# A change to a kernel

A Trainium2 kernel in Tile for eight cores. Each change is traced through the code before it is run; then its result is given, and at the end why.

## The reference

~~~python
import numpy as np
import jax
import jax.numpy as jnp
def _softmax(x, axis=-1):
    return jax.nn.softmax(x, axis=axis)
def _gelu(x):
    return jax.nn.gelu(x, approximate=True)
def _silu(x):
    return jax.nn.silu(x)
def _sigmoid(x):
    return jax.nn.sigmoid(x)
def _layernorm(x, axis=-1, eps=1e-05):
    m = jnp.mean(x, axis=axis, keepdims=True)
    v = jnp.var(x, axis=axis, keepdims=True)
    return (x - m) / jnp.sqrt(v + eps)
def _scatter_add(tgt, idx, src, axis=0):
    return tgt.at[idx].add(src)
def _segment_sum(src, seg, n):
    return jax.ops.segment_sum(src, seg, n)
kernel_name = 'mk_prb_d1_jaxref_r8_b21353'
def setup_float32(seed: int=0):
    np.random.seed(seed)
    _w = jnp.asarray
    def _L0_attn_setup():
        import jax, jax.numpy as jnp
        import numpy as np
        import math
        N_EMBED = 256
        N_HEAD = 16
        HEAD_DIM = N_EMBED // N_HEAD // 2
        LAYER = 2
        LAMBDA_INIT = 0.8 - 0.6 * math.exp(-0.3 * (LAYER - 1))
        B, T = (2, 256)
        EPS = 1e-05
        def _causal_sdpa(q, k, v):
            Tq = q.shape[2]
            scale = 1.0 / math.sqrt(q.shape[-1])
            scores = jnp.einsum('bhqd,bhkd->bhqk', q, k) * scale
            mask = jnp.tril(jnp.ones((Tq, Tq), dtype=bool))
            scores = jnp.where(mask, scores, -jnp.inf)
            probs = jax.nn.softmax(scores, axis=-1)
            return jnp.einsum('bhqk,bhkv->bhqv', probs, v)
        key = jax.random.key(0)
        ks = jax.random.split(key, 7)
        s = 1.0 / math.sqrt(N_EMBED)
        return {'x': jax.random.normal(ks[0], (B, T, N_EMBED), dtype=jnp.float32), 'Wqkv': jax.random.normal(ks[1], (N_EMBED, 3 * N_EMBED), dtype=jnp.float32) * s, 'Wproj': jax.random.normal(ks[2], (N_EMBED, N_EMBED), dtype=jnp.float32) * s, 'lambda_q1': jax.random.normal(ks[3], (HEAD_DIM,), dtype=jnp.float32) * 0.1, 'lambda_k1': jax.random.normal(ks[4], (HEAD_DIM,), dtype=jnp.float32) * 0.1, 'lambda_q2': jax.random.normal(ks[5], (HEAD_DIM,), dtype=jnp.float32) * 0.1, 'lambda_k2': jax.random.normal(ks[6], (HEAD_DIM,), dtype=jnp.float32) * 0.1}
    _L0_attn_in = _L0_attn_setup()
    def _L0_ffn_setup():
        import jax, jax.numpy as jnp
        import numpy as np
        BF16 = jnp.bfloat16
        E4M3 = jnp.float8_e4m3fn
        FEATURES = 256
        HIDDEN = 1024
        B, S = (4, 256)
        def _qdot(x, w, out_dtype=BF16):
            return jnp.dot(x.astype(E4M3), w.astype(E4M3), preferred_element_type=out_dtype)
        key = jax.random.key(0)
        k1, k2, k3 = jax.random.split(key, 3)
        x = jax.random.normal(k1, (B, S, FEATURES), dtype=BF16)
        w_gating = jax.random.normal(k2, (2, FEATURES, HIDDEN), dtype=jnp.float32) / np.sqrt(FEATURES)
        w_linear = jax.random.normal(k3, (HIDDEN, FEATURES), dtype=jnp.float32) / np.sqrt(HIDDEN)
        return {'x': x, 'w_gating': w_gating, 'w_linear': w_linear}
    _L0_ffn_in = _L0_ffn_setup()
    _d = {'L0_attn_x': _L0_attn_in['x'], 'L0_attn_Wqkv': _L0_attn_in['Wqkv'], 'L0_attn_Wproj': _L0_attn_in['Wproj'], 'L0_attn_lambda_q1': _L0_attn_in['lambda_q1'], 'L0_attn_lambda_k1': _L0_attn_in['lambda_k1'], 'L0_attn_lambda_q2': _L0_attn_in['lambda_q2'], 'L0_attn_lambda_k2': _L0_attn_in['lambda_k2'], 'L0_ffn_w_gating': _L0_ffn_in['w_gating'], 'L0_ffn_w_linear': _L0_ffn_in['w_linear']}
    _x0 = _d['L0_attn_x']
    _d['L0_attn_x'] = jax.random.normal(jax.random.fold_in(jax.random.key(0), 1), (1, 1024, 256), dtype=_x0.dtype)
    del _x0
    return _d
def reference_float32(L0_attn_x, L0_attn_Wqkv, L0_attn_Wproj, L0_attn_lambda_q1, L0_attn_lambda_k1, L0_attn_lambda_q2, L0_attn_lambda_k2, L0_ffn_w_gating, L0_ffn_w_linear):
    def _L0_attn_ref(x, Wqkv, Wproj, lambda_q1, lambda_k1, lambda_q2, lambda_k2):
        import jax, jax.numpy as jnp
        import numpy as np
        import math
        N_EMBED = 256
        N_HEAD = 16
        HEAD_DIM = N_EMBED // N_HEAD // 2
        LAYER = 2
        LAMBDA_INIT = 0.8 - 0.6 * math.exp(-0.3 * (LAYER - 1))
        B, T = (2, 256)
        EPS = 1e-05
        def _causal_sdpa(q, k, v):
            Tq = q.shape[2]
            scale = 1.0 / math.sqrt(q.shape[-1])
            scores = jnp.einsum('bhqd,bhkd->bhqk', q, k) * scale
            mask = jnp.tril(jnp.ones((Tq, Tq), dtype=bool))
            scores = jnp.where(mask, scores, -jnp.inf)
            probs = jax.nn.softmax(scores, axis=-1)
            return jnp.einsum('bhqk,bhkv->bhqv', probs, v)
        Bx, Tx, Cfull = x.shape
        C = Cfull // 2
        qkv = x @ Wqkv
        q1, k1, q2, k2, v = jnp.split(qkv, [C, 2 * C, 3 * C, 4 * C], axis=-1)
        def heads(t, d):
            return t.reshape(Bx, Tx, N_HEAD, d).transpose(0, 2, 1, 3)
        q1, k1, q2, k2 = (heads(t, HEAD_DIM) for t in (q1, k1, q2, k2))
        v = heads(v, 2 * HEAD_DIM)
        lam = jnp.exp(jnp.dot(lambda_q1, lambda_k1)) - jnp.exp(jnp.dot(lambda_q2, lambda_k2)) + LAMBDA_INIT
        A1 = _causal_sdpa(q1, k1, v)
        A2 = _causal_sdpa(q2, k2, v)
        diff = A1 - lam * A2
        rms = jnp.sqrt(jnp.mean(diff * diff, axis=-1, keepdims=True) + EPS)
        diff = diff / rms
        diff = (1.0 - LAMBDA_INIT) * diff
        out = diff.transpose(0, 2, 1, 3).reshape(Bx, Tx, Cfull)
        return out @ Wproj
    def _L0_ffn_ref(x, w_gating, w_linear):
        import jax, jax.numpy as jnp
        import numpy as np
        BF16 = jnp.bfloat16
        E4M3 = jnp.float8_e4m3fn
        FEATURES = 256
        HIDDEN = 1024
        B, S = (4, 256)
        def _qdot(x, w, out_dtype=BF16):
            return jnp.dot(x.astype(E4M3), w.astype(E4M3), preferred_element_type=out_dtype)
        ff_gate = _qdot(x, w_gating[0])
        gate_value = jax.nn.gelu(ff_gate)
        ff1 = _qdot(x, w_gating[1])
        activations = gate_value * ff1
        outputs = _qdot(activations, w_linear)
        return outputs
    x = L0_attn_x
    xn = _layernorm(x, axis=-1)
    x = x + _L0_attn_ref(xn, L0_attn_Wqkv, L0_attn_Wproj, L0_attn_lambda_q1, L0_attn_lambda_k1, L0_attn_lambda_q2, L0_attn_lambda_k2) + _L0_ffn_ref(xn, L0_ffn_w_gating, L0_ffn_w_linear)
    return x
_drawn_inputs = setup_float32
def setup_float32(seed=0):
    import zlib
    import numpy as np
    out = dict(_drawn_inputs(seed))
    spreads = {}
    factors = {'L0_attn_lambda_k1': 41.885, 'L0_attn_lambda_q2': 6.881, 'L0_attn_lambda_k2': 4.014}
    for name, (base, spread) in spreads.items():
        noise = np.random.default_rng([zlib.crc32(name.encode()), seed]).standard_normal(out[name].shape)
        drawn = base * np.exp(spread * noise) if base else spread * noise
        out[name] = jnp.asarray(drawn.astype(out[name].dtype))
    for name, factor in factors.items():
        out[name] = (out[name] * factor).astype(out[name].dtype)
    return out
def setup_inputs():
    return {k: jnp.asarray(v).astype(jnp.bfloat16) for k, v in setup_float32(0).items()}
def reference(**inputs):
    out = reference_float32(**{k: v.astype(jnp.float32) for k, v in inputs.items()})
    return jax.tree.map(lambda v: v.astype(jnp.bfloat16), out)
~~~

## The kernel

This version passes the check below.

~~~python
import math
import concourse.bass as bass
from concourse import mybir
BF = mybir.dt.bfloat16
F32 = mybir.dt.float32
U16 = mybir.dt.uint16
U32 = mybir.dt.uint32
ACT = mybir.ActivationFunctionType
OP = mybir.AluOpType
AX = mybir.AxisListType
LAMBDA_INIT = 0.8 - 0.6 * math.exp(-0.3 * (2 - 1))
EPS = 1e-5
ALL8 = ("core_a", "core_b", "hbm")
C_GELU = math.sqrt(2.0 / math.pi)
TMIN = 2.0 ** -6
SC = 1.0 / math.sqrt(8.0)
KR = 1.0 / (1.0 - LAMBDA_INIT) ** 2
def max_guarded(nc, tc, cp, wp, pp, every_x, wqkv_sb, wproj_sb, every_y, nlam, nhalf, ident, out):
    V = nc.vector
    G = nc.gpsimd
    dnf = cp.tile([128, 8, 256], BF, name="dnf")
    w_h = cp.tile([128, 2, 2, 8], BF, name="w_h")
    wv_h = cp.tile([128, 2, 16], BF, name="wv_h")
    qk_h = cp.tile([8, 2, 1024], BF, name="qk_h")
    v_h = cp.tile([128, 8, 16], BF, name="v_h")
    a_t = cp.tile([128, 8, 16], F32, name="a_t")
    a_h = cp.tile([128, 2, 8, 16], F32, name="a_h")
    df = cp.tile([128, 8, 16], F32, name="dfg")
    sq = cp.tile([128, 8, 16], F32, name="sqg")
    ss = cp.tile([128, 8], F32, name="ssg")
    rr = cp.tile([128, 8], F32, name="rrg")
    dn_h = cp.tile([128, 8, 16], BF, name="dn_h")
    dn_i = cp.tile([128, 256], BF, name="dn_i")
    fo_i = cp.tile([128, 256], F32, name="fo_i")
    pfa = cp.tile([128, 8, 256], F32, name="pfa")
    foa = cp.tile([128, 8, 256], BF, name="foa")
    with tc.For_i(0, 16, 1) as h:
        for c in range(2):
            G.tensor_copy(out=wv_h[:, c, :], in_=wqkv_sb[:, c, bass.ds(h * 16 + 512, 16)])
        pv = pp.tile([128, 8, 16], F32, name="pv", tag="A", bufs=1)
        for r in range(8):
            for c in range(2):
                nc.tensor.matmul(pv[:, r, :], lhsT=every_x[:, r, c, :], rhs=wv_h[:, c, :], start=(c == 0), stop=(c == 1))
        V.tensor_copy(out=v_h[:], in_=pv[:])
        with tc.For_i(0, 2, 1) as t:
            for c in range(2):
                for k in range(2):
                    G.tensor_copy(out=w_h[:, c, k, :], in_=wqkv_sb[:, c, bass.ds(h * 8 + t * 256 + k * 128, 8)])
            for k in range(2):
                ps = pp.tile([8, 1024], F32, name="ps", tag="S", bufs=3)
                for n in range(2):
                    for c in range(2):
                        nc.tensor.matmul(ps[:, n * 512:(n + 1) * 512], lhsT=w_h[:, c, k, :], rhs=every_x[:, 4 * n:4 * n + 4, c, :],
                                         start=(c == 0), stop=(c == 1))
                V.tensor_copy(out=qk_h[:, k, :], in_=ps[:])
            for i in range(8):
                w = (i + 1) * 128
                ps = pp.tile([128, 1024], F32, name="ps", tag="S", bufs=3)
                for c0 in range(0, w, 512):
                    c1 = min(w, c0 + 512)
                    nc.tensor.matmul(ps[:, c0:c1], lhsT=qk_h[:, 0, i * 128:w], rhs=qk_h[:, 1, c0:c1], start=True, stop=True)
                sc = wp.tile([128, 1024], F32, name="sc", tag="sc", bufs=2)
                nc.scalar.copy(out=sc[:, 0:w], in_=ps[:, 0:w])
                G.affine_select(out=sc[:, i * 128:w], in_=sc[:, i * 128:w], compare_op=OP.is_ge, fill=-3.0e38,
                                base=0, pattern=[[-1, 128]], channel_multiplier=1)
                mx = wp.tile([128, 1], F32, name="mx", tag="mx", bufs=2)
                V.tensor_reduce(out=mx[:], in_=sc[:, 0:w], axis=AX.X, op=OP.max)
                nm = wp.tile([128, 1], F32, name="nm", tag="nm", bufs=2)
                V.tensor_scalar(out=nm[:], in0=mx[:], scalar1=-SC, scalar2=None, op0=OP.mult)
                pe = wp.tile([128, 1024], BF, name="pe", tag="pe", bufs=2)
                nc.scalar.activation(out=pe[:, 0:w], in_=sc[:, 0:w], func=ACT.Exp, scale=SC, bias=nm[:])
                den = wp.tile([128, 1], F32, name="den", tag="den", bufs=2)
                V.reduce_sum(out=den[:], in_=pe[:, 0:w], axis=AX.X)
                V.reciprocal(out=den[:], in_=den[:])
                pt = pp.tile([128, 8, 128], BF, name="ptg", tag="B", bufs=1)
                for j in range(i + 1):
                    nc.tensor.transpose(out=pt[:, j, :], in_=pe[:, j * 128:(j + 1) * 128], identity=ident[:])
                ptg = wp.tile([128, 8, 128], BF, name="pts", tag="pts", bufs=2)
                V.tensor_copy(out=ptg[:, 0:i + 1, :], in_=pt[:, 0:i + 1, :])
                ao = pp.tile([128, 16], F32, name="ao", tag="A", bufs=1)
                for j in range(i + 1):
                    nc.tensor.matmul(ao[:], lhsT=ptg[:, j, :], rhs=v_h[:, j, :], start=(j == 0), stop=(j == i))
                V.tensor_scalar(out=a_t[:, i, :], in0=ao[:], scalar1=den[:], scalar2=None, op0=OP.mult)
            G.tensor_copy(out=a_h[:, bass.ds(t, 1), :, :], in_=a_t[:].unsqueeze(1))
        V.scalar_tensor_tensor(out=df[:], in0=a_h[:, 1], scalar=nlam[:], in1=a_h[:, 0], op0=OP.mult, op1=OP.add)
        V.tensor_tensor(out=sq[:], in0=df[:], in1=df[:], op=OP.mult)
        V.reduce_sum(out=ss[:], in_=sq[:], axis=AX.X)
        V.tensor_scalar(out=ss[:], in0=ss[:], scalar1=KR / 16.0, scalar2=KR * EPS, op0=OP.mult, op1=OP.add)
        G.tensor_tensor(out=rr[:], in0=ss[:], in1=nhalf[:, 0:8], op=OP.pow)
        V.tensor_tensor(out=dn_h[:], in0=df[:], in1=rr[:].unsqueeze(2).to_broadcast([128, 8, 16]), op=OP.mult)
        G.tensor_copy(out=dnf[:, :, bass.ds(h * 16, 16)], in_=dn_h[:])
    with tc.For_i(0, 8, 1) as i:
        G.tensor_copy(out=dn_i[:].unsqueeze(1), in_=dnf[:, bass.ds(i, 1), :])
        pd = pp.tile([128, 2, 128], BF, name="pdg", tag="B", bufs=1)
        for c in range(2):
            nc.tensor.transpose(out=pd[:, c, :], in_=dn_i[:, c * 128:(c + 1) * 128], identity=ident[:])
        dT = wp.tile([128, 2, 128], BF, name="dTg", tag="dTg", bufs=2)
        V.tensor_copy(out=dT[:], in_=pd[:])
        pf = pp.tile([128, 256], F32, name="pfg", tag="A", bufs=1)
        for c in range(2):
            nc.tensor.matmul(pf[:], lhsT=dT[:, c, :], rhs=wproj_sb[:, c, :], start=(c == 0), stop=(c == 1))
        V.tensor_copy(out=fo_i[:], in_=pf[:])
        G.tensor_copy(out=pfa[:, bass.ds(i, 1), :], in_=fo_i[:].unsqueeze(1))
    V.tensor_tensor(out=foa[:], in0=pfa[:], in1=every_y[:], op=OP.add)
    nc.sync.dma_start(out=out[0].rearrange("(n p) f -> p n f", p=128), in_=foa[:])
def input_shard_spec():
    return {
        "L0_attn_x": (None, ALL8, None),
        "L0_ffn_w_gating": (None, None, ALL8),
        "L0_ffn_w_linear": (ALL8, None),
    }
def kernel(tc, ins, outs):
    nc = tc.nc
    x = ins["L0_attn_x"]
    wqkv = ins["L0_attn_Wqkv"]
    wproj = ins["L0_attn_Wproj"]
    wg = ins["L0_ffn_w_gating"]
    wl = ins["L0_ffn_w_linear"]
    out = outs[0]
    with (
        tc.sbuf_pool(name="cst", bufs=1) as cp,
        tc.sbuf_pool(name="wrk", bufs=3) as wp,
        tc.psum_pool(name="ps", bufs=2) as pp,
    ):
        V = nc.vector
        G = nc.gpsimd
        x_sb = cp.tile([128, 256], BF, name="x_sb")
        nc.sync.dma_start(out=x_sb[:], in_=x[0])
        wqkv_sb = cp.tile([128, 2, 768], BF, name="wqkv_sb")
        wqkv_v = wqkv.rearrange("(t p) f -> p t f", p=128)
        nc.scalar.dma_start(out=wqkv_sb[:, :, 0:512], in_=wqkv_v[:, :, 0:512])
        nc.sync.dma_start(out=wqkv_sb[:, :, 512:768], in_=wqkv_v[:, :, 512:768])
        wcat = cp.tile([128, 768], BF, name="wcat")
        nc.sync.dma_start(
            out=wcat[:, 0:512].rearrange("p (g t f) -> p g t f", g=2, t=2),
            in_=wg.rearrange("g (t p) f -> p g t f", p=128),
        )
        nc.sync.dma_start(out=wcat[:, 512:768], in_=wl[:, :])
        lam_sb = cp.tile([128, 4, 8], BF, name="lam_sb")
        for i, nm in enumerate(["L0_attn_lambda_q1", "L0_attn_lambda_q2", "L0_attn_lambda_k1", "L0_attn_lambda_k2"]):
            nc.sync.dma_start(out=lam_sb[:, i, :], in_=ins[nm][:].partition_broadcast(128))
        wproj_sb = cp.tile([128, 2, 256], BF, name="wproj_sb")
        nc.sync.dma_start(out=wproj_sb[:], in_=wproj.rearrange("(t p) f -> p t f", p=128))
        ident = cp.tile([128, 128], BF, name="ident")
        G.memset(ident[:], 0.0)
        G.affine_select(out=ident[:], in_=ident[:], compare_op=OP.not_equal, fill=1.0,
                        base=0, pattern=[[-1, 128]], channel_multiplier=1)
        nhalf = cp.tile([128, 16], F32, name="nhalf")
        G.memset(nhalf[:], -0.5)
        v_sb = cp.tile([128, 8, 2, 17], BF, name="v_sb")
        wz = cp.tile([128, 512], BF, name="wz")
        V.memset(wz[:], 0.0)
        V.memset(v_sb[:], 1.0)
        epsln = cp.tile([128, 1], F32, name="epsln")
        V.memset(epsln[:], EPS)
        epsr = cp.tile([128, 1], F32, name="epsr")
        V.memset(epsr[:], KR * EPS)
        qkT = cp.tile([128, 2, 1024], BF, name="qkT")
        V.memset(qkT[:], 0.0)
        wga = cp.tile([128, 8, 256], BF, name="wga")
        wua = cp.tile([128, 8, 256], BF, name="wua")
        wda = cp.tile([128, 8, 256], BF, name="wda")
        every_y = cp.tile([128, 8, 256], BF, name="every_y")
        every_x = cp.tile([128, 8, 2, 128], BF, name="every_x")
        recs = cp.tile([128, 32], F32, name="recs")
        ones = cp.tile([128, 1], BF, name="ones")
        V.memset(ones[:], 1.0)
        bad = cp.tile([1, 1], mybir.dt.int32, name="bad")
        oks = cp.tile([1, 8, 32], F32, name="oks")
        groups = [[0, 1, 2, 3], [4, 5], [6], [7]]
        steps = [2, 4, 4, 4, 4, 4, 4, 4, 4, 2]
        dall = [cp.tile([128, len(g) * 2, 128], BF, name=f"dall{i}") for i, g in enumerate(groups)]
        with (
            tc.collective(
                replica_groups=[list(range(8))],
                shared_outs=[qkT[:], v_sb[:], every_x[:], wga[:], wua[:], wda[:], every_y[:]] + [oks[:]] + [d[:] for d in dall],
                sems=8 + len(groups),
            ) as cc,
            tc.manual_schedule(),
        ):
            sqk, sv, sy, sg, su_, sdn, sok, sx = cc.sems[0:8]
            sd = cc.sems[8:]
            def busy(ps, n, times):
                for _ in range(times):
                    nc.tensor.matmul(ps, lhsT=wz[:, 0:128], rhs=wz[:, 0:n], start=True, stop=True)
            jk = pp.tile([128, 512], F32, name="jk", tag="S", bufs=3)
            busy(jk[:], 512, 7)
            st = cp.tile([128, 6], F32, name="st")
            V.bn_stats(out=st[:], in_=x_sb[:])
            mv = cp.tile([128, 2], F32, name="mv")
            V.bn_aggr(out=mv[:], in_=st[:])
            std = cp.tile([128, 1], F32, name="std")
            nc.scalar.activation(out=std[:], in_=mv[:, 1:2], func=ACT.Sqrt, bias=epsln[:])
            warm = cp.tile([128, 1], F32, name="warm")
            nc.scalar.activation(out=warm[:], in_=epsln[:], func=ACT.Exp)
            rstd = cp.tile([128, 1], F32, name="rstd")
            V.reciprocal(out=rstd[:], in_=std[:])
            xnb = cp.tile([128, 256], BF, name="xnb")
            V.tensor_scalar(out=xnb[:], in0=x_sb[:], scalar1=mv[:, 0:1], scalar2=rstd[:],
                            op0=OP.subtract, op1=OP.mult)
            pt = pp.tile([128, 2, 128], BF, name="pt", tag="B", bufs=1)
            for t in range(2):
                nc.tensor.transpose(out=pt[:, t, :], in_=xnb[:, t * 128:(t + 1) * 128], identity=ident[:])
            jk = pp.tile([128, 512], F32, name="jk", tag="S", bufs=3)
            busy(jk[:, 0:128], 128, 3)
            xnT = cp.tile([128, 2, 128], BF, name="xnT")
            V.tensor_copy(out=xnT[:], in_=pt[:])
            qks = cp.tile([128, 4, 128], BF, name="qks")
            pqs = []
            for t in range(2):
                pq = pp.tile([128, 2, 128], F32, name="pq", tag="S", bufs=3)
                for k in range(2):
                    for c in range(2):
                        f0 = (2 * t + k) * 128
                        nc.tensor.matmul(pq[:, k, :], lhsT=wqkv_sb[:, c, f0:f0 + 128], rhs=xnT[:, c, :],
                                         start=(c == 0), stop=(c == 1))
                pqs.append(pq)
            pvv = pp.tile([128, 256], F32, name="pvv", tag="S", bufs=3)
            for c in range(2):
                nc.tensor.matmul(pvv[:], lhsT=xnT[:, c, :], rhs=wqkv_sb[:, c, 512:768], start=(c == 0), stop=(c == 1))
            jk = pp.tile([128, 512], F32, name="jk", tag="S", bufs=3)
            busy(jk[:], 512, 6)
            vs = cp.tile([128, 256], BF, name="vs")
            nc.scalar.copy(out=qks[:, 0:2, :], in_=pqs[0][:])
            nc.scalar.copy(out=vs[:], in_=pvv[:])
            wqe = cp.tile([128, 768], U16, name="wqe")
            wqm = cp.tile([128, 768], BF, name="wqm")
            wqs = cp.tile([128, 768], BF, name="wqs")
            wq8 = cp.tile([128, 768], BF, name="wq8")
            V.tensor_scalar(out=wqe[:], in0=wcat[:].bitcast(U16), scalar1=0x7F80, scalar2=None, op0=OP.bitwise_and)
            V.tensor_scalar(out=wqm[:], in0=wqe[:].bitcast(BF), scalar1=TMIN, scalar2=24.0, op0=OP.max, op1=OP.mult)
            V.tensor_copy(out=qks[:, 2:4, :], in_=pqs[1][:])
            V.tensor_tensor(out=wqs[:], in0=wcat[:], in1=wqm[:], op=OP.add)
            V.tensor_tensor(out=wq8[:], in0=wqs[:], in1=wqm[:], op=OP.subtract)
            for t in range(2):
                for h in range(2):
                    m = 2 * t + h
                    cc.remote_dma_broadcast_einops(qkT[32 * m:32 * m + 8], qks[64 * h:64 * h + 64, 2 * t:2 * t + 2, :],
                                                   remote_sem=sqk, rearrange="R (S d) k b -> S d k (R b)")
            cc.remote_dma_broadcast_einops(v_sb[:, :, :, 0:16], vs[:].rearrange("p (h s d) -> p h s d", h=2, s=8),
                                           remote_sem=sv, rearrange="R p h S d -> S p R h d")
            for q, (wt, sem) in enumerate(((wga, sg), (wua, su_), (wda, sdn))):
                cc.remote_dma_broadcast_einops(wt[:], wq8[:, q * 256:(q + 1) * 256], remote_sem=sem, repeat="R p f -> S p R f")
            cc.remote_dma_broadcast_einops(every_x[:], xnT[:], remote_sem=sx, repeat="R p k f -> S p R k f")
            xn = cp.tile([128, 256], F32, name="xn")
            xe = cp.tile([128, 256], U32, name="xe")
            xm = cp.tile([128, 256], F32, name="xm")
            xs = cp.tile([128, 256], BF, name="xs")
            xq = cp.tile([128, 256], BF, name="xq")
            lp = cp.tile([128, 2, 8], F32, name="lp")
            ls = cp.tile([128, 2], F32, name="ls")
            le = cp.tile([128, 2], F32, name="le")
            nlam = cp.tile([128, 1], F32, name="nlam")
            V.tensor_tensor(out=lp[:], in0=lam_sb[:, 0:2, :], in1=lam_sb[:, 2:4, :], op=OP.mult)
            V.tensor_scalar(out=xn[:], in0=x_sb[:], scalar1=mv[:, 0:1], scalar2=rstd[:],
                            op0=OP.subtract, op1=OP.mult)
            V.reduce_sum(out=ls[:], in_=lp[:], axis=AX.X)
            nc.scalar.activation(out=le[:], in_=ls[:], func=ACT.Exp)
            V.tensor_scalar(out=xe[:], in0=xn[:].bitcast(U32), scalar1=0x7F800000, scalar2=None, op0=OP.bitwise_and)
            V.tensor_tensor(out=nlam[:], in0=le[:, 1:2], in1=le[:, 0:1], op=OP.subtract)
            V.tensor_scalar(out=xm[:], in0=xe[:].bitcast(F32), scalar1=TMIN, scalar2=24.0, op0=OP.max, op1=OP.mult)
            V.tensor_scalar(out=nlam[:], in0=nlam[:], scalar1=-LAMBDA_INIT, scalar2=None, op0=OP.add)
            V.tensor_tensor(out=xs[:], in0=xn[:], in1=xm[:], op=OP.add)
            V.tensor_tensor(out=xq[:], in0=xs[:], in1=xm[:], op=OP.subtract)
            xqT = cp.tile([128, 2, 128], BF, name="xqT")
            cc.wait_inc(sqk, 64, acquire=[qkT[:]])
            blocks = [(i, j) for i in range(8) for j in [i] + list(range(i))]
            cuts = [0]
            for n in steps:
                cuts.append(cuts[-1] + n)
            assert cuts[-1] == len(blocks)
            acc_t = {}
            first = {}
            prs = {}
            def acc_slot(i):
                key = 1 if i >= 6 else 0
                if key not in acc_t:
                    acc_t[key] = pp.tile([128, 8 if key else 24, 17], F32, name=f"acc{key}", tag="A", bufs=1)
                return key, (i - 6 if key else i) * 4
            def scores(k):
                blk = blocks[cuts[k]:cuts[k + 1]]
                sus = [pp.tile([128, 2, 4, 128], F32, name="su", tag="S", bufs=3) for _ in range(2)]
                for bi, (i, j) in enumerate(blk):
                    for p in range(2):
                        for h in range(2):
                            r = 32 * (2 * p + h)
                            nc.tensor.matmul(sus[p][:, h, bi, :], lhsT=qkT[r:r + 32, 1, j * 128:(j + 1) * 128],
                                             rhs=qkT[r:r + 32, 0, i * 128:(i + 1) * 128], start=True, stop=True)
                prs[k] = []
                for p in range(2):
                    nb = len(blk)
                    pr = wp.tile([128, 2, 4, 128], BF, name="pr", tag="pr", bufs=6)
                    nc.scalar.activation(out=pr[:, :, 0:nb, :], in_=sus[p][:, :, 0:nb, :], func=ACT.Exp, scale=SC)
                    for bi, (i, j) in enumerate(blk):
                        if i == j:
                            G.affine_select(out=pr[:, :, bi, :], in_=pr[:, :, bi, :], compare_op=OP.is_ge,
                                            fill=0.0, base=0, pattern=[[0, 2], [1, 128]], channel_multiplier=-1)
                    prs[k].append(pr)
            def values(k, p, tiles=range(8)):
                blk = blocks[cuts[k]:cuts[k + 1]]
                for bi, (i, j) in enumerate(blk):
                    if i not in tiles:
                        continue
                    key, m0 = acc_slot(i)
                    for h in range(2):
                        nc.tensor.matmul(acc_t[key][:, m0 + 2 * p + h, :], lhsT=prs[k][p][:, h, bi, :], rhs=v_sb[:, j, h, :],
                                         start=(key not in first), stop=(j == max(i - 1, 0)), skip_group_check=True)
                        first[key] = True
            def run(*lists):
                lists = [list(x) for x in lists]
                while any(lists):
                    for x in lists:
                        if x:
                            x.pop(0)()
            def norm_ops(gi, tail):
                g = groups[gi]
                n = len(g)
                key, m0 = acc_slot(g[0])
                a = acc_t[key][:, m0:m0 + 4 * n, :]
                rec = recs[:, g[0] * 4:(g[-1] + 1) * 4]
                A = wp.tile([128, n * 4, 16], F32, name="A", tag="A", bufs=2)
                Av = A[:].rearrange("p (n t h) d -> p n t (h d)", n=n, t=2)
                df = wp.tile([128, n * 2, 16], F32, name="df", tag="df", bufs=2)
                sq = wp.tile([128, n * 2, 16], F32, name="sq", tag="sq", bufs=2)
                ss = wp.tile([128, n * 2], F32, name="ss", tag="ss", bufs=2)
                rr = wp.tile([128, n * 2], F32, name="rr", tag="rr", bufs=2)
                rq = wp.tile([128, n * 2], F32, name="rq", tag="rq", bufs=2)
                drr[gi] = (df, rr)
                ops = [
                    lambda: V.reciprocal(out=rec, in_=a[:, :, 16]),
                    lambda: V.tensor_tensor(out=A[:], in0=a[:, :, 0:16],
                                            in1=rec.unsqueeze(2).to_broadcast([128, n * 4, 16]), op=OP.mult),
                    lambda: V.scalar_tensor_tensor(out=df[:].rearrange("p (n h) d -> p n (h d)", n=n), in0=Av[:, :, 1, :],
                                                   scalar=nlam[:], in1=Av[:, :, 0, :], op0=OP.mult, op1=OP.add),
                    lambda: V.tensor_tensor(out=sq[:], in0=df[:], in1=df[:], op=OP.mult),
                    lambda: V.reduce_sum(out=ss[:], in_=sq[:], axis=AX.X),
                ]
                if tail:
                    ops += [
                        lambda: nc.scalar.activation(out=rq[:], in_=ss[:], func=ACT.Sqrt, scale=KR / 16.0, bias=epsr[:]),
                        lambda: V.reciprocal(out=rr[:], in_=rq[:]),
                    ]
                else:
                    def rs():
                        V.tensor_scalar(out=ss[:], in0=ss[:], scalar1=KR / 16.0, scalar2=KR * EPS, op0=OP.mult, op1=OP.add)
                        G.tensor_tensor(out=rr[:], in0=ss[:], in1=nhalf[:, 0:n * 2], op=OP.pow)
                    ops.append(rs)
                return ops
            drr = {}
            def send(gi, tag="B"):
                df, rr = drr[gi]
                n = len(groups[gi])
                dn = wp.tile([128, n * 32], BF, name="dn", tag=f"dn{gi}", bufs=1)
                dT = wp.tile([n * 32, 128], BF, name="dT", tag=f"dT{gi}", bufs=1)
                pd = pp.tile([n * 32, 128], BF, name="pd", tag=tag, bufs=3 if tag == "S" else 1)
                def fin():
                    V.tensor_copy(out=dT[:], in_=pd[:])
                    cc.remote_dma_broadcast_einops(dall[gi][:], dT[:], remote_sem=sd[gi],
                                                   repeat="R (m d) b -> S (R d) m b", sizes={"d": 16})
                eng = V if gi == 3 else G
                return [
                    lambda: eng.tensor_tensor(out=dn[:].rearrange("p (m d) -> p m d", d=16), in0=df[:],
                                            in1=rr[:].unsqueeze(2).to_broadcast([128, n * 2, 16]), op=OP.mult),
                    lambda: nc.tensor.transpose(out=pd[:], in_=dn[:], identity=ident[:]),
                    fin,
                ]
            gu = cp.tile([128, 2, 8, 128], BF, name="gu")
            act = cp.tile([128, 1024], BF, name="act")
            actq = cp.tile([128, 1024], BF, name="actq")
            s1 = cp.tile([128, 1024], BF, name="s1")
            s2 = cp.tile([128, 1024], BF, name="s2")
            th = cp.tile([128, 1024], F32, name="th")
            ge = cp.tile([128, 1024], BF, name="ge")
            ae = cp.tile([128, 1024], U16, name="ae")
            am = cp.tile([128, 1024], BF, name="am")
            asm = cp.tile([128, 1024], BF, name="asm")
            gg = gu[:, 0].rearrange("p a b -> p (a b)")
            uu = gu[:, 1].rearrange("p a b -> p (a b)")
            def ffn_up(g, f):
                pg = pp.tile([128, 4, 128], F32, name="pg", tag="B", bufs=1)
                busy(pg[:].rearrange("p a b -> p (a b)"), 512, 2 if g else 1)
                for hh in range(4):
                    for t in range(2):
                        nc.tensor.matmul(pg[:, hh, :],
                                         lhsT=(wua if g else wga)[:, 4 * f + hh, t * 128:(t + 1) * 128],
                                         rhs=xqT[:, t, :], start=(t == 0), stop=(t == 1))
                dst = gu[:, g, 4 * f:4 * f + 4, :]
                if g == 0:
                    V.tensor_copy(out=dst, in_=pg[:])
                else:
                    V.tensor_scalar(out=dst, in0=pg[:], scalar1=0.5, scalar2=None, op0=OP.mult)
            def gelu_a(f):
                sl = slice(f * 512, (f + 1) * 512)
                return [
                    lambda: V.tensor_tensor(out=s1[:, sl], in0=gg[:, sl], in1=gg[:, sl], op=OP.mult),
                    lambda: V.tensor_scalar(out=s1[:, sl], in0=s1[:, sl], scalar1=0.044715, scalar2=1.0, op0=OP.mult, op1=OP.add),
                    lambda: V.tensor_tensor(out=s2[:, sl], in0=s1[:, sl], in1=gg[:, sl], op=OP.mult),
                    lambda: nc.scalar.activation(out=th[:, sl], in_=s2[:, sl], func=ACT.Tanh, scale=C_GELU),
                ]
            def gelu_b(f):
                sl = slice(f * 512, (f + 1) * 512)
                return [
                    lambda: V.scalar_tensor_tensor(out=ge[:, sl], in0=th[:, sl], scalar=1.0, in1=gg[:, sl], op0=OP.add, op1=OP.mult),
                    lambda: V.tensor_tensor(out=act[:, sl], in0=ge[:, sl], in1=uu[:, sl], op=OP.mult),
                    lambda: V.tensor_scalar(out=ae[:, sl], in0=act[:, sl].bitcast(U16), scalar1=0x7F80, scalar2=None, op0=OP.bitwise_and),
                    lambda: V.tensor_scalar(out=am[:, sl], in0=ae[:, sl].bitcast(BF), scalar1=TMIN, scalar2=24.0, op0=OP.max, op1=OP.mult),
                    lambda: V.tensor_tensor(out=asm[:, sl], in0=act[:, sl], in1=am[:, sl], op=OP.add),
                    lambda: V.tensor_tensor(out=actq[:, sl], in0=asm[:, sl], in1=am[:, sl], op=OP.subtract),
                ]
            pos = []
            def ffn_down(f):
                if f == 0:
                    pos.append(pp.tile([128, 256], F32, name="po", tag="B", bufs=1))
                po = pos[0]
                for k in range(4 * f, 4 * f + 4):
                    nc.tensor.matmul(po[:], lhsT=actq[:, k * 128:(k + 1) * 128], rhs=wda[:, k, :],
                                     start=(k == 0), stop=(k == 7))
            def ffn_fin(filler):
                po = pos[0]
                ff = cp.tile([128, 256], BF, name="ff")
                V.tensor_copy(out=ff[:], in_=po[:])
                filler()
                yy = cp.tile([128, 256], BF, name="yy")
                V.tensor_tensor(out=yy[:], in0=ff[:], in1=x_sb[:], op=OP.add)
                cc.remote_dma_broadcast_einops(every_y[:], yy[:], remote_sem=sy, repeat="R p f -> S p R f")
            fos = [cp.tile([128, len(g), 256], BF, name=f"fo{gi}") for gi, g in enumerate(groups)]
            pfs = {}
            def project(gi):
                n = len(groups[gi])
                pfs[gi] = pp.tile([128, n, 256], F32, name="pf", tag="S", bufs=3)
                for ii in range(n):
                    for h in range(2):
                        nc.tensor.matmul(pfs[gi][:, ii, :], lhsT=dall[gi][:, 2 * ii + h, :], rhs=wproj_sb[:, h, :],
                                         start=(h == 0), stop=(h == 1))
            def add_y(gi):
                i, n = groups[gi][0], len(groups[gi])
                for ii in range(0, n, 2):
                    m = min(2, n - ii)
                    nc.tensor.matmul(pfs[gi][:, ii:ii + m, :], lhsT=ident[:], rhs=every_y[:, i + ii:i + ii + m, :],
                                     start=False, stop=True, skip_group_check=True)
            def finish(gi):
                i, n = groups[gi][0], len(groups[gi])
                V.tensor_tensor(out=fos[gi][:], in0=pfs[gi][:], in1=every_y[:, i:i + n, :], op=OP.add)
            def store(gi, eng):
                g = groups[gi]
                eng.dma_start(out=out[0, g[0] * 128:(g[-1] + 1) * 128, :].rearrange("(n p) f -> p n f", p=128), in_=fos[gi][:])
            def spin(times, tag="B"):
                jk = pp.tile([128, 512], F32, name="jk", tag=tag, bufs=3 if tag == "S" else 1)
                busy(jk[:], 512, times)
            def vals(k, tiles=range(8)):
                values(k, 0, tiles)
                values(k, 1, tiles)
            def spin(times, tag="B"):
                jk = pp.tile([128, 512], F32, name="jk", tag=tag, bufs=3 if tag == "S" else 1)
                busy(jk[:], 512, times)
            def vals(k, tiles=range(8)):
                values(k, 0, tiles)
                values(k, 1, tiles)
            scores(0)
            scores(1)
            pt2 = pp.tile([128, 2, 128], BF, name="pt2", tag="B", bufs=1)
            for t in range(2):
                nc.tensor.transpose(out=pt2[:, t, :], in_=xq[:, t * 128:(t + 1) * 128], identity=ident[:])
            V.tensor_copy(out=xqT[:], in_=pt2[:])
            scores(2)
            cc.wait_inc(sg, 16, acquire=[wga[:]])
            ffn_up(0, 0)
            cc.wait_inc(sv, 16, acquire=[v_sb[:]])
            vals(0)
            g0 = gelu_a(0)
            run(g0[:3])
            scores(3)
            g0[3]()
            vals(1)
            ffn_up(0, 1)
            g1 = gelu_a(1)
            scores(4)
            vals(2)
            n0 = norm_ops(0, False)
            run(n0[:2], g1[:2])
            cc.wait_inc(su_, 16, acquire=[wua[:]])
            b0 = gelu_b(0)
            run(g1[2:3], n0[2:3])
            ffn_up(1, 0)
            scores(5)
            g1[3]()
            vals(3)
            run(n0[3:], b0[:2])
            ffn_up(1, 1)
            scores(6)
            vals(4)
            b1 = gelu_b(1)
            run(b0[2:], b1[:2])
            cc.wait_inc(sdn, 16, acquire=[wda[:]])
            t0 = send(0)
            t0[0]()
            spin(2)
            scores(7)
            vals(5, range(6))
            spin(2)
            n1 = norm_ops(1, False)
            run(n1[:2])
            scores(8)
            t0[1]()
            vals(5, [6])
            vals(6)
            run(b1[2:4], n1[2:4])
            t0[2]()
            run(b1[4:], n1[4:])
            t1 = send(1, "S")
            t1[0]()
            vals(7, [6])
            n2 = norm_ops(2, False)
            run(n2[:2])
            ffn_down(0)
            scores(9)
            ffn_down(1)
            run(n2[2:])
            t2 = send(2, "S")
            t2[0]()
            ffn_fin(lambda: None)
            vals(7, [7])
            vals(8)
            values(9, 0)
            values(9, 1)
            t1[1]()
            t2[1]()
            cc.wait_inc(sd[0], 16, acquire=[dall[0][:]])
            project(0)
            spin(3)
            n3 = norm_ops(3, True)
            run(n3[:2])
            t1[2]()
            t2[2]()
            run(n3[2:])
            t3 = send(3, "B")
            run(t3[:2])
            okc = cp.tile([128, 32], F32, name="okc")
            okq = cp.tile([128, 32], BF, name="okq")
            V.tensor_scalar(out=okc[:], in0=recs[:], scalar1=1e-30, scalar2=1e30, op0=OP.max, op1=OP.min)
            V.tensor_tensor(out=okq[:], in0=okc[:], in1=recs[:], op=OP.is_equal)
            pk = pp.tile([1, 32], F32, name="pk", tag="S", bufs=3)
            nc.tensor.matmul(pk[:], lhsT=ones[:], rhs=okq[:], start=True, stop=True)
            t3[2]()
            cc.wait_inc(sy, 16, acquire=[every_y[:]])
            finish(0)
            store(0, nc.sync)
            cc.wait_inc(sd[1], 16, acquire=[dall[1][:]])
            project(1)
            cc.wait_inc(sd[2], 16, acquire=[dall[2][:]])
            project(2)
            okn = cp.tile([1, 32], F32, name="okn")
            V.tensor_copy(out=okn[:], in_=pk[:])
            cc.remote_dma_broadcast_einops(oks[:], okn[:], remote_sem=sok, repeat="R p b -> S p R b")
            finish(1)
            store(1, nc.sync)
            finish(2)
            store(2, nc.sync)
            cc.wait_inc(sd[3], 16, acquire=[dall[3][:]])
            project(3)
            finish(3)
            store(3, nc.scalar)
            cc.wait_inc(sx, 16, acquire=[every_x[:]])
            cc.wait_inc(sok, 16, acquire=[oks[:]])
            okt = cp.tile([1, 1], F32, name="okt")
            V.reduce_sum(out=okt[:], in_=oks[:].rearrange("p a b -> p (a b)"), axis=AX.X)
            V.tensor_scalar(out=bad[:], in0=okt[:], scalar1=-1.0, scalar2=32768.0, op0=OP.mult, op1=OP.add)
        nbad = nc.values_load(bad[0:1, 0:1], min_val=0, max_val=32768, skip_runtime_bounds_check_because="a count of flags")
        with tc.If(nbad > 0, preferred_fallthrough_block=False):
            max_guarded(nc, tc, cp, wp, pp, every_x, wqkv_sb, wproj_sb, every_y, nlam, nhalf, ident, out)
~~~

## The check

Each version is built for the chip and then run in the instruction-level simulator with its race detector on. The run must end, and the outputs must be finite and agree with the reference within bounds. A version can fail by a data race, a semaphore race, a deadlock, NaN or inf, wrong values, a read of memory that it has not written, or a refusal by the build. The simulator fills memory that was never written with NaN and refuses most reads of bytes that still belong to an earlier tile. Tile gives a tile its slot at its first write; tiles of one tag take their slots in the order in which the code first writes them, while other ready work may be reordered; a deadlock over slots is found when the kernel is built. The race detector takes semaphore waits and drains, with what follows from them, as order. Queue order serves between TensorE's matmuls and transposes, except in the row-tile case below; on another engine it does not order a compute instruction's write after an earlier compute instruction's read, whatever the distance. It also counts as data races, when nothing orders them, two engines on one PSUM bank and 32-partition quadrant, reads included; two matmuls from different row tiles of one tiling mode into one bank and quadrant; and two Pool instructions in which different Q7 cores both read or both write the same 16 partitions, the cores being counted from each operand's start partition. A wait on an engine's compute instruction covers its earlier compute instructions. Most reads of SBUF or PSUM bytes last written under another tensor's name are refused, padding included.

## Change 1, to the kernel above

~~~diff
--- before.py
+++ after.py
@@ -145,6 +145,14 @@
         G.memset(ident[:], 0.0)
         G.affine_select(out=ident[:], in_=ident[:], compare_op=OP.not_equal, fill=1.0,
                         base=0, pattern=[[-1, 128]], channel_multiplier=1)
+        cmask = cp.tile([128, 192], BF, name="cmask")
+        G.memset(cmask[:], 0.0)
+        G.affine_select(out=cmask[:].rearrange("p (a c) -> p a c", a=3), in_=cmask[:].rearrange("p (a c) -> p a c", a=3),
+                        compare_op=OP.is_ge, fill=-1e30, base=64, pattern=[[0, 3], [1, 64]], channel_multiplier=-1)
+        G.affine_select(out=cmask[0:64, 0:64], in_=cmask[0:64, 0:64], compare_op=OP.is_ge, fill=-1e30,
+                        base=0, pattern=[[1, 64]], channel_multiplier=-1)
+        vp = cp.tile([128, 4, 2, 2, 17], BF, name="vp")
+        G.memset(vp[:], 0.0)
         nhalf = cp.tile([128, 16], F32, name="nhalf")
         G.memset(nhalf[:], -0.5)
         v_sb = cp.tile([128, 8, 2, 17], BF, name="v_sb")
@@ -168,7 +176,7 @@
         bad = cp.tile([1, 1], mybir.dt.int32, name="bad")
         oks = cp.tile([1, 8, 32], F32, name="oks")
         groups = [[0, 1, 2, 3], [4, 5], [6], [7]]
-        steps = [2, 4, 4, 4, 4, 4, 4, 4, 4, 2]
+        steps = [4, 8, 8, 8, 8, 8, 8, 8, 8]
         dall = [cp.tile([128, len(g) * 2, 128], BF, name=f"dall{i}") for i, g in enumerate(groups)]
         with (
             tc.collective(
@@ -264,48 +272,79 @@
             V.tensor_tensor(out=xq[:], in0=xs[:], in1=xm[:], op=OP.subtract)
             xqT = cp.tile([128, 2, 128], BF, name="xqT")
             cc.wait_inc(sqk, 64, acquire=[qkT[:]])
-            blocks = [(i, j) for i in range(8) for j in [i] + list(range(i))]
+            units = []
+            for a in range(0, 8, 2):
+                units += [("P", a, a, 0), ("D", a, a, 1), ("D", a + 1, a + 1, 1)]
+                units += [("F", i, j, q) for i in (a, a + 1) for j in range(i) for q in range(2)]
             cuts = [0]
             for n in steps:
                 cuts.append(cuts[-1] + n)
-            assert cuts[-1] == len(blocks)
+            assert cuts[-1] == len(units)
             acc_t = {}
-            first = {}
             prs = {}
             def acc_slot(i):
                 key = 1 if i >= 6 else 0
                 if key not in acc_t:
-                    acc_t[key] = pp.tile([128, 8 if key else 24, 17], F32, name=f"acc{key}", tag="A", bufs=1)
-                return key, (i - 6 if key else i) * 4
+                    n = 2 if key else 6
+                    acc_t[key] = pp.tile([128, n, 4, 17], F32, name=f"acc{key}", tag="A", bufs=1)
+                    nc.tensor.matmul(acc_t[key][:].rearrange("p n m d -> p (n m d)"), lhsT=wz[:, 0:128], rhs=wz[:, 0:n * 68],
+                                     start=True, stop=True, skip_group_check=True)
+                return acc_t[key], i - 6 if key else i
+            def merged(blk):
+                out = []
+                for u, (kind, i, j, q) in enumerate(blk):
+                    if kind == "F" and q == 1 and out and out[-1][1:5] == ("F", i, j, 0):
+                        out[-1] = (out[-1][0], "F", i, j, 0, 2)
+                    else:
+                        out.append((u, kind, i, j, q, 1))
+                return out
             def scores(k):
-                blk = blocks[cuts[k]:cuts[k + 1]]
-                sus = [pp.tile([128, 2, 4, 128], F32, name="su", tag="S", bufs=3) for _ in range(2)]
-                for bi, (i, j) in enumerate(blk):
+                blk = units[cuts[k]:cuts[k + 1]]
+                nb = len(blk)
+                sus = [pp.tile([128, 2, 8, 64], F32, name="su", tag="S", bufs=3) for _ in range(2)]
+                mms = {}
+                for p in range(2):
+                    for h in range(2):
+                        r = 32 * (2 * p + h)
+                        su, mm = sus[p], []
+                        mms[p, h] = mm
+                        diag = [u for u, x in enumerate(blk) if x[0] != "F"]
+                        for u, kind, i, j, q, w in merged(blk):
+                            if diag and u == diag[0]:
+                                m0 = 0 if kind == "P" else (1 if i % 2 == 0 else 2)
+                                mm.append((su[:, h, u:u + len(diag), :].rearrange("p a b -> p (a b)"), ident[:],
+                                           cmask[:, m0 * 64:(m0 + len(diag)) * 64]))
+                            if kind == "P":
+                                for z in range(2):
+                                    c = (i + z) * 128
+                                    mm.append((su[64 * z:64 * z + 64, h, u, :], qkT[r:r + 32, 1, c:c + 64], qkT[r:r + 32, 0, c:c + 64]))
+                            else:
+                                c = i * 128 + 64 * q
+                                mm.append((su[:, h, u:u + w, :].rearrange("p a b -> p (a b)"),
+                                           qkT[r:r + 32, 1, j * 128:(j + 1) * 128], qkT[r:r + 32, 0, c:c + 64 * w]))
+                for n in range(len(mms[0, 0])):
                     for p in range(2):
                         for h in range(2):
-                            r = 32 * (2 * p + h)
-                            nc.tensor.matmul(sus[p][:, h, bi, :], lhsT=qkT[r:r + 32, 1, j * 128:(j + 1) * 128],
-                                             rhs=qkT[r:r + 32, 0, i * 128:(i + 1) * 128], start=True, stop=True)
+                            o, l, m = mms[p, h][n]
+                            nc.tensor.matmul(o, lhsT=l, rhs=m, start=(n == 0), stop=(n == len(mms[p, h]) - 1), skip_group_check=True)
                 prs[k] = []
                 for p in range(2):
-                    nb = len(blk)
-                    pr = wp.tile([128, 2, 4, 128], BF, name="pr", tag="pr", bufs=6)
+                    pr = wp.tile([128, 2, 8, 64], BF, name="pr", tag="pr", bufs=6)
                     nc.scalar.activation(out=pr[:, :, 0:nb, :], in_=sus[p][:, :, 0:nb, :], func=ACT.Exp, scale=SC)
-                    for bi, (i, j) in enumerate(blk):
-                        if i == j:
-                            G.affine_select(out=pr[:, :, bi, :], in_=pr[:, :, bi, :], compare_op=OP.is_ge,
-                                            fill=0.0, base=0, pattern=[[0, 2], [1, 128]], channel_multiplier=-1)
                     prs[k].append(pr)
             def values(k, p, tiles=range(8)):
-                blk = blocks[cuts[k]:cuts[k + 1]]
-                for bi, (i, j) in enumerate(blk):
+                for u, kind, i, j, q, w in merged(units[cuts[k]:cuts[k + 1]]):
                     if i not in tiles:
                         continue
-                    key, m0 = acc_slot(i)
+                    acc, s = acc_slot(i)
                     for h in range(2):
-                        nc.tensor.matmul(acc_t[key][:, m0 + 2 * p + h, :], lhsT=prs[k][p][:, h, bi, :], rhs=v_sb[:, j, h, :],
-                                         start=(key not in first), stop=(j == max(i - 1, 0)), skip_group_check=True)
-                        first[key] = True
+                        m = 2 * p + h
+                        l = prs[k][p][:, h, u:u + w, :].rearrange("p a b -> p (a b)")
+                        if kind == "P":
+                            o, v = acc[0:64, s:s + 2, m, :], vp[:, i // 2, h, :, :]
+                        else:
+                            o, v = acc[64 * q:64 * q + 64 * w, s, m, :], v_sb[:, j, h, :]
+                        nc.tensor.matmul(o, lhsT=l, rhs=v, start=False, stop=True, skip_group_check=True)
             def run(*lists):
                 lists = [list(x) for x in lists]
                 while any(lists):
@@ -315,8 +354,8 @@
             def norm_ops(gi, tail):
                 g = groups[gi]
                 n = len(g)
-                key, m0 = acc_slot(g[0])
-                a = acc_t[key][:, m0:m0 + 4 * n, :]
+                acc, s0 = acc_slot(g[0])
+                a = acc[:, s0:s0 + n].rearrange("p n m d -> p (n m) d")
                 rec = recs[:, g[0] * 4:(g[-1] + 1) * 4]
                 A = wp.tile([128, n * 4, 16], F32, name="A", tag="A", bufs=2)
                 Av = A[:].rearrange("p (n t h) d -> p n t (h d)", n=n, t=2)
@@ -326,13 +365,14 @@
                 rr = wp.tile([128, n * 2], F32, name="rr", tag="rr", bufs=2)
                 rq = wp.tile([128, n * 2], F32, name="rq", tag="rq", bufs=2)
                 drr[gi] = (df, rr)
+                W = V if tail else G
                 ops = [
                     lambda: V.reciprocal(out=rec, in_=a[:, :, 16]),
                     lambda: V.tensor_tensor(out=A[:], in0=a[:, :, 0:16],
                                             in1=rec.unsqueeze(2).to_broadcast([128, n * 4, 16]), op=OP.mult),
                     lambda: V.scalar_tensor_tensor(out=df[:].rearrange("p (n h) d -> p n (h d)", n=n), in0=Av[:, :, 1, :],
                                                    scalar=nlam[:], in1=Av[:, :, 0, :], op0=OP.mult, op1=OP.add),
-                    lambda: V.tensor_tensor(out=sq[:], in0=df[:], in1=df[:], op=OP.mult),
+                    lambda: W.tensor_tensor(out=sq[:], in0=df[:], in1=df[:], op=OP.mult),
                     lambda: V.reduce_sum(out=ss[:], in_=sq[:], axis=AX.X),
                 ]
                 if tail:
@@ -342,7 +382,7 @@
                     ]
                 else:
                     def rs():
-                        V.tensor_scalar(out=ss[:], in0=ss[:], scalar1=KR / 16.0, scalar2=KR * EPS, op0=OP.mult, op1=OP.add)
+                        G.tensor_scalar(out=ss[:], in0=ss[:], scalar1=KR / 16.0, scalar2=KR * EPS, op0=OP.mult, op1=OP.add)
                         G.tensor_tensor(out=rr[:], in0=ss[:], in1=nhalf[:, 0:n * 2], op=OP.pow)
                     ops.append(rs)
                 return ops
@@ -392,7 +432,7 @@
             def gelu_a(f):
                 sl = slice(f * 512, (f + 1) * 512)
                 return [
-                    lambda: V.tensor_tensor(out=s1[:, sl], in0=gg[:, sl], in1=gg[:, sl], op=OP.mult),
+                    lambda: G.tensor_tensor(out=s1[:, sl], in0=gg[:, sl], in1=gg[:, sl], op=OP.mult),
                     lambda: V.tensor_scalar(out=s1[:, sl], in0=s1[:, sl], scalar1=0.044715, scalar2=1.0, op0=OP.mult, op1=OP.add),
                     lambda: V.tensor_tensor(out=s2[:, sl], in0=s1[:, sl], in1=gg[:, sl], op=OP.mult),
                     lambda: nc.scalar.activation(out=th[:, sl], in_=s2[:, sl], func=ACT.Tanh, scale=C_GELU),
@@ -417,11 +457,9 @@
                                      start=(k == 0), stop=(k == 7))
             def ffn_fin(filler):
                 po = pos[0]
-                ff = cp.tile([128, 256], BF, name="ff")
-                V.tensor_copy(out=ff[:], in_=po[:])
                 filler()
                 yy = cp.tile([128, 256], BF, name="yy")
-                V.tensor_tensor(out=yy[:], in0=ff[:], in1=x_sb[:], op=OP.add)
+                V.tensor_tensor(out=yy[:], in0=po[:], in1=x_sb[:], op=OP.add)
                 cc.remote_dma_broadcast_einops(every_y[:], yy[:], remote_sem=sy, repeat="R p f -> S p R f")
             fos = [cp.tile([128, len(g), 256], BF, name=f"fo{gi}") for gi, g in enumerate(groups)]
             pfs = {}
@@ -466,6 +504,9 @@
             cc.wait_inc(sg, 16, acquire=[wga[:]])
             ffn_up(0, 0)
             cc.wait_inc(sv, 16, acquire=[v_sb[:]])
+            for z in range(2):
+                G.tensor_copy(out=vp[64 * z:64 * z + 64, :, :, z, :],
+                              in_=v_sb[0:64].rearrange("p (a z) h d -> p a z h d", z=2)[:, :, z])
             vals(0)
             g0 = gelu_a(0)
             run(g0[:3])
@@ -509,20 +550,17 @@
             run(b1[4:], n1[4:])
             t1 = send(1, "S")
             t1[0]()
+            ffn_down(0)
+            ffn_down(1)
+            ffn_fin(lambda: None)
             vals(7, [6])
             n2 = norm_ops(2, False)
-            run(n2[:2])
-            ffn_down(0)
-            scores(9)
-            ffn_down(1)
-            run(n2[2:])
+            run(n2)
             t2 = send(2, "S")
             t2[0]()
-            ffn_fin(lambda: None)
             vals(7, [7])
-            vals(8)
-            values(9, 0)
-            values(9, 1)
+            values(8, 0)
+            values(8, 1)
             t1[1]()
             t2[1]()
             cc.wait_inc(sd[0], 16, acquire=[dall[0][:]])
~~~

### Trace

1. The hunks in order.
 - Setup adds `cmask` [128,192] BF (memset, two affine_selects) and `vp` [128,4,2,2,17] BF (memset), all on Pool.
 - `steps` becomes nine entries.
 - `blocks` becomes `units` of kinds P, D and F, each 64 queries wide.
 - `acc_slot` makes a 4-D tile on tag A and writes it once with a zero matmul.
 - `scores` adds mask matmuls into `su` (tag S) and drops the Pool affine_select on `pr`.
 - `values` accumulates with `start=False`.
 - `norm_ops` takes `a` from the 4-D tile and, where `tail` is false, moves `sq` and the `ss` scaling to Pool.
 - `gelu_a` moves its first square to Pool.
 - `ffn_fin` adds straight from `po` (tag B).
 - The main line fills `vp` from `v_sb`, moves `ffn_down` and `ffn_fin` earlier, and drops `scores(9)`.

2. Do the counts agree with `assert cuts[-1] == len(units)`? Pair a=0: 3+2=5. Pair a=2: 3+4+6=13. Pair a=4: 3+8+10=21. Pair a=6: 3+12+14=29. The total is 68, and 4+8*8=68, so the assert holds.
 Cuts: 0,4,12,20,28,36,44,52,60,68. Landmarks: P0,D0,D1 at 0-2; F1 at 3-4; P2,D2,D3 at 5-7; F2 at 8-11; F3 at 12-17; P4,D4,D5 at 18-20; F4 at 21-28; F5 at 29-38; P6,D6,D7 at 39-41; F6 at 42-53; F7 at 54-67.

3. Is the mask right? Blocks 1 and 2 keep 0 where 64+c-p>=0, which is the causal test for queries 64..127 of a tile against 128 keys. Block 0 on partitions 64-127 gives c-(p-64)>=0, the first half of tile i+1. On partitions 0-63 the first select always keeps, then the second gives c-p>=0. Elsewhere -1e30 leads Exp to 0. `ident` times `cmask` is finite.

4. Do the start flags keep the sums? Each `su` is 2*8*64*4 = 4096 bytes, two banks, with h picking the bank, so each (p,h) has its own.
 k=0: n=0 is the mask over columns 0..191 with start=True on 128 partitions; P at z=0 and z=1 then D add onto set bits, and F lands on cleared bits.
 k=1: F(1,0,1) starts on all 128 partitions; the mask overwrites cleared columns and D adds.
 k=3: D5 alone takes m0=2, `cmask[:,128:192]`.
 k=8: four merged F pairs, no mask. The Trainium skill's PSUM page states that a `first_mm` clears the whole bank on the written quadrants, and that a later matmul overwrites where the bit is clear and adds where it is set. This fits.

5. Do row tiles collide in one bank? Within one `scores` call, scores at row tile r stay in their own bank. The mask uses all 128 rows, another tiling mode than 32 rows, so it is not a pair of row tiles of one mode. Within one `su` tile, TensorE queue order covers the rest.

6. Does the accumulator hold? acc0 is 6*68*4 = 1632 bytes, one bank; the zero matmul has N=408 and covers all of it, setting bits on all quadrants, so `start=False` adds onto 0. P has K=128, M=64, N=34: `vp` holds tile a in z=0 on partitions 0-63 and tile a+1 in z=1 on 64-127, with zeros from the memset elsewhere, so `acc[0:64, s:s+2, m, :]` gets both tiles. F with w=2 writes 128 partitions; q=1 alone writes 64-127.

7. Is the `vp` fill ordered? The z=1 copy writes partitions 64-127 with cores counted from its own start, while the memset wrote them with cores 4-7. That is a Pool write after write by different cores, and it needs a wait. Tile tracks WAW on the tile `vp` and owns all semaphores; the emitted wait is not printed, so this stays a small open risk. The two copies both read `v_sb[0:64]` with the same cores, and write different partitions.

8. Can slots lock? `scores(8)` writes `pr` slots of `scores(5)`, still read by `vals(5, [6])` printed after it. ACT would wait on TensorE there; but the matmuls of `scores(8)` need only `su` slots, freed by earlier Exps whose `pr` slots depend on vals(3) and vals(4), printed earlier. TensorE then reaches `vals(5, [6])` and ACT goes on. acc1's first write comes in that same call, after `run(n1[:2])`, the last reads of acc0. On tag B, pd of `t0` is read by `t0[2]` before `po`, and `po` is read by `ffn_fin` before `spin(3)`. No cycle appears.

9. Are the moved operands legal? Pool gets `sq`, `df`, `ss`, `s1` and `gg`, all SBUF. `yy` reads one PSUM input on VectorE. `actq` for both halves is written by `b0` and `b1` before the moved `ffn_down` calls.

10. Is each unit consumed exactly once? The calls are vals(0) to vals(4) in full, `vals(5, range(6))`, `vals(5, [6])`, `vals(6)`, `vals(7, [6])`, `vals(7, [7])`, then k=8 in full.
 k=7 is units 52-59: F6 at 52-53 and F7 at 54-59, both covered.
 k=5 is units 36-43: F5 at 36-38, P6 at 39, D6 at 40, D7 at 41, F6 at 42-43. The first call takes i=5. The second takes i=6: P6, D6 and F6. D7 is `("D", a + 1, a + 1, 1)` with a=6, so i=7; `if i not in tiles: continue` skips it in both calls.
 In the old list k=5 was blocks 18-21, three of tile 5 and (6,6), so the filters were complete there. Now no call takes D7.

11. What does that do? D7 holds queries 960..1023 against keys 896..1023. Its scores and Exp are made, but acc1 slot 1, partitions 64-127, never receives them. Numerator and the ones column both lack them, so the softmax runs over keys 0..895 only: 65 to 128 keys of up to 1024 are lost.
 `recs` stays positive and finite, so the flags of `okq` stay 1 and `bad` is 0; `max_guarded` does not run and cannot overwrite the rows. With about a tenth of the weight gone, `df` moves by roughly a third of its size, and the RMS division keeps that error at full scale: about 0.2 on an attention term of about 0.64, in 64 rows of 1024.

12. Weighing. The omission of D7 is certain on every schedule and gives finite, wrong rows 960..1023. The Pool write of `vp` is only a possible race, and nothing printed shows a build refusal, a lock or an unwritten read. The remaining doubt is how loose the bounds are. The forecast is wrong values.

Verdict before the run: it gives wrong values (chance of passing: 7 in 100).

### Result

The version gave wrong values.

~~~text
AssertionError: relative error 2.892409e-02 > 2e-2
assert 0.02892408629831537 < 0.02
~~~

## Trying a fix

Steps 10 and 11 found it: D7, unit 41 of k=5, matches neither `vals(5, range(6))` nor `vals(5, [6])`. Rows 960..1023 are therefore wrong, which fits 2.892409e-02 against the bound 2e-2. The second call has to admit tile 7; the other filtered calls are complete.

~~~diff
--- before.py
+++ after.py
@@ -544,5 +544,5 @@
             scores(8)
             t0[1]()
-            vals(5, [6])
+            vals(5, [6, 7])
             vals(6)
             run(b1[2:4], n1[2:4])
~~~

With tile 7 admitted, each of the 68 units reaches its accumulator once. D7 adds two matmuls per p onto acc1, already zeroed by P6's first use, and its `pr` tiles are read in that same call anyway, so no slot lives longer. The bound may be tight, and the bf16 rounding that `ffn_fin` dropped shifts values slightly, but the missing block explains an error only just above 2e-2. Chance of passing: 93 in 100.

The patched version passed the check.

The run confirms that step 10's omission caused the failure and that admitting tile 7 suffices for the check; the patched version was not run on a chip. The patch cures the fault: D7 now reaches acc1, and nothing of the change is given up. A separate `vals(5, [7])` would have to stand before `run(n3[:2])`, which reads tile 7's part of acc1.

## Why change 1 failed

The rule comes from the code: every unit must be added into the accumulator exactly once, so the filters applied to one k must together name every tile index in its batch. In the original kernel k=5 was three blocks of tile 5 and (6,6), so `[6]` was complete; each diagonal block was one entry under its own tile's index, and tile 7 began later.

A chip would execute the same omission and return the same wrong rows (not run).

The trace in hindsight. The forecast was right, by the real cause. Step 10 decided it, by listing units 36-43 against the two filters. Steps 2, 4 and 6 recount as well: 68 units against 4+8*8, 4096 bytes for `su` and 1632 for acc0.

Step 7 rested on an unprinted wait for the `vp` fill. The patched version keeps that memset and both copies and passed with the race detector on, so the check finds no race there; nothing is settled about a chip. The same run bears out step 8's finding of no lock. The doubt in step 12 about loose bounds is settled by the failing run. Step 11's error size, about 0.2 in 64 of 1024 rows, was a rough estimate; the message gives only the overall figure.

To carry over. When a work list is regrouped into new batches, enumerate each batch that is consumed through a filter and check that the filters at its call sites together cover every tile index in it. Here a normalising column that loses the same terms kept the result finite and the guard silent.
